# A change to a kernel

A Trainium2 kernel in raw Bass. Each change is traced through the code before it is run; then its result is given, and at the end why.

## The inputs

From the reference program:

~~~python
kernel_name = 'mk_cond_resid_d2_seqx_r4_488e15'
~~~

The reference program's inputs, by name, type and shape:

~~~text
x: float32 [4, 512, 256]
cond_1024: float32 [4, 256]
L0_cond_base_up: float32 [256, 256]
L0_cond_base_down: float32 [256, 256]
L0_cond_ln_gamma: float32 [256]
L0_cond_ln_beta: float32 [256]
L0_cond_W1: float32 [256, 256]
L0_cond_bias1: float32 [256]
L0_cond_W2: float32 [256, 8192]
L0_cond_bias2: float32 [8192]
L1_cond_Wx: float32 [256, 256]
L1_cond_Wh: float32 [256, 256]
L1_cond_b: float32 [256]
~~~

## The kernel

This version passes the check below. Parts that the changes do not touch are left out, as marked.

~~~python
from contextlib import ExitStack
import concourse.bass as bass
from concourse import mybir
F32 = mybir.dt.float32
BF16 = mybir.dt.bfloat16
ALU = mybir.AluOpType
ACT = mybir.ActivationFunctionType
AX = mybir.AxisListType
P = 128
RANK = 8
LN_EPS = 1e-5
TS = 16
PAIR = 2 * TS
NPART = 3
def adaptive_lowrank_then_recurrence(nc, x, cond, base_up, base_down, ln_gamma, ln_beta, W1, bias1, W2,
                                     bias2, Wx, Wh, b_rnn, out):
    B, T, D = x.shape
    K2 = D // P
    NTYPE = 4
    A1, B1, A2, B2 = range(NTYPE)
    Q = B * RANK
    WCOL = D * RANK
    CH = 512
    NCH = WCOL // CH
    HC = CH // 2
    NTT = T // P
    NTILE = T // TS
    NPAIR = NTILE // 2
    RING = 2 * PAIR
    TC = TS * B
    DH = HC // RANK
    W = 52
    BL = PAIR
    NBL = T // BL
    T0 = 2 * BL
    WARM = 16
    assert B * PAIR == P
    assert Q == 32 and K2 == 2 and D == 256 and T == 512 and NCH == 4
    with ExitStack() as ctx:
        def sb(name, shape, dt=F32):
            return ctx.enter_context(nc.sbuf_tensor(name, shape, dt))
        def sem(name):
            return ctx.enter_context(nc.semaphore(name))
        bank = [ctx.enter_context(nc.psum_tensor(f"bank{i}", [P, 512], F32)) for i in range(8)]
        cond_sb = sb("cond_sb", [B, D])
        gamma_sb = sb("gamma_sb", [B, D])
        beta_sb = sb("beta_sb", [B, D])
        w1_sb = sb("w1_sb", [P, K2, D])
# ... lines 49 to 55 stand in the diff
        wh_sb = sb("wh_sb", [P, K2, D])
        b_rows = sb("b_rows", [NPART, D])
        zeros = sb("zeros", [P, P])
        ident = sb("ident", [P, P])
        sel3 = sb("sel3", [P, P // RANK, RANK])
        rmask = sb("rmask", [P, RANK])
        bmask = sb("bmask", [P, B])
        qmask = sb("qmask", [P, NCH])
        quadrant = sb("quadrant", [NCH, NCH, Q])
        ones = sb("ones", [P, TC // 2], BF16)
# ... lines 66 to 69 left out
        cn = sb("cn", [B, D])
        eps_sb = sb("eps_sb", [B, 1])
        cT = sb("cT", [P, K2, B])
        gT = sb("gT", [P, K2, B])
        gRep = sb("gRep", [P, K2, B, RANK])
        wmul = sb("wmul", [P, 2, HC])
        fac = [sb(f"fac{j}", [P, 2, DH]) for j in range(NTYPE)]
        a2T = sb("a2T", [P, K2, NCH, Q])
        b1T = sb("b1T", [P, K2, NCH, Q])
        b2d = sb("b2d", [P, D])
        a1d = sb("a1d", [P, D])
        upT = sb("upT", [P, K2, D])
        xT = sb("xT", [P, K2, B, T])
        u0_sb = sb("u0_sb", [P, B, T0])
        v0_sb = sb("v0_sb", [P, B, BL])
        mid0 = sb("mid0", [P, K2, B, T0])
        u_sb = sb("u_sb", [P, B, BL])
        v_sb = sb("v_sb", [P, B, BL])
# ... lines 88 to 101 stand in the diff
        l_ring = sb("l_ring", [P, K2, 2, W], BF16)
        y_sb = sb("y_sb", [P, K2, B, PAIR])
        o_sb = sb("o_sb", [P, D])
        h_hi = h_ring[:].bitcast(BF16).rearrange("p k s (b w) -> p k s b w", w=2)[:, :, :, :, 1]
        h_start_hi = h_start[:].bitcast(BF16).rearrange("p k (b w) -> p k b w", w=2)[:, :, :, 1]
        r_hi = r_ring[:].bitcast(BF16).rearrange("p k s (b w) -> p k s b w", w=2)[:, :, :, :, 1]
        ld_cond = sem("ld_cond")
        ld_gb = sem("ld_gb")
# ... lines 110 to 117 stand in the diff
        ld_b = sem("ld_b")
        ld_wx = sem("ld_wx")
        ld_wh = sem("ld_wh")
        const_ready = sem("const_ready")
        pool_step = sem("pool_step")
        dve_step = sem("dve_step")
        quadrant_ready = sem("quadrant_ready")
        var_ready = sem("var_ready")
        std_ready = sem("std_ready")
        cn_ready = sem("cn_ready")
        condT_ready = sem("condT_ready")
        cT_psum = sem("cT_psum")
        cT_ready = sem("cT_ready")
        hpre_ready = sem("hpre_ready")
        g_ready = sem("g_ready")
        grep_ready = sem("grep_ready")
        tr_ready = sem("tr_ready")
        tr_moved = sem("tr_moved")
        upT_psum = sem("upT_psum")
        upT_ready = sem("upT_ready")
        w_ready = [sem(f"w_ready{j}") for j in range(NTYPE)]
        fac_ready = [sem(f"fac_ready{j}") for j in range(NTYPE)]
        b2d_ready = sem("b2d_ready")
        a1d_ready = sem("a1d_ready")
        a2T_psum = sem("a2T_psum")
# ... lines 143 to 153 left out
        x2_next = sem("x2_next")
        rows_psum = sem("rows_psum")
        rows_moved = sem("rows_moved")
        fu_psum = sem("fu_psum")
        fu_ready = sem("fu_ready")
        fmid_psum = sem("fmid_psum")
        fmid_ready = sem("fmid_ready")
        fv_psum = sem("fv_psum")
        fv_ready = sem("fv_ready")
# ... lines 163 to 175 stand in the diff
        z_ready = sem("z_ready")
        y_ready = sem("y_ready")
        yT_ready = sem("yT_ready")
# ... lines 179 to 191 stand in the diff
            return h_start[:, k] if pair == 0 and s == 0 else h_ring[:, k, slot(pair, s - 1)]
        def state_hi_before(pair, s, k):
            return h_start_hi[:, k] if pair == 0 and s == 0 else h_hi[:, k, slot(pair, s - 1)]
        SUMS, TURN, ROWS = 3, 4, 5
        FILL, TURN_ROWS = 10, 12
        U, DOWN, DOWN_U, V, UP, UP_V = range(6)
        DOWN_STEPS = {0: (U, 0, 0), 1: (U, 0, 1), 2: (DOWN, 0, 0), 3: (DOWN, 0, 1), 4: (DOWN, 1, 0), 5: (DOWN, 1, 1),
# ... lines 199 to 205 stand in the diff
            return blk if blk < NBL else None
        def product_of(tile, i):
            if block_of(tile) is None:
                return None
            return (DOWN_STEPS if tile % 2 else UP_STEPS).get(i)
        def unit_of(u):
            return 1 + u // B, u % B
        def zbank(p, q, m):
            return bank[4 * p + 2 * q + m]
        def free_bank(tile, r):
            return bank[4 * (1 - tile % 2) + r]
        def fill_out(tile, r):
            return free_bank(tile, 1 + r)[:, P:2 * P]
        def rows_out(tile):
            return free_bank(tile, 3)[:, 2 * P:4 * P]
        def more_rows_out(h):
            return free_bank(0, h)[:, 2 * P:4 * P]
        def over_pairs(body):
            for pair in range(NPAIR):
                body(pair, pair == 0, pair == NPAIR - 1)
        @block.sync
# ... lines 227 to 249 stand in the diff
                sp.wait_ge(o_ready, done_pair + 1)
                sp.dma_start(out[:, PAIR * done_pair:PAIR * (done_pair + 1), :], o_sb[:]).then_inc(out_done, 16)
            def output(pair, first, last):
                if not first:
                    write_pair(pair - 1)
                if last:
                    write_pair(pair)
            over_pairs(output)
            sp.wait_ge(out_done, 16 * NPAIR)
        @block.gpsimd
        def _(pool):
# ... lines 261 to 265 left out
            nc.gpsimd.affine_select(out=ident[:], in_=zeros[:], compare_op=ALU.not_equal, fill=1.0, base=0,
# ... lines 267 to 272 left out
            nc.gpsimd.tensor_copy(quadrant[:], ident[0:NCH, 0:NCH].unsqueeze(2).broadcast_to(
                [NCH, NCH, Q])).then_inc(quadrant_ready, 1)
# ... lines 275 to 279 left out
            def parts(src, dst):
                then_wait(nc.gpsimd.tensor_copy(dst[0][:], src[:]))
                then_wait(nc.gpsimd.tensor_tensor(wres[:, 0], src[:], dst[0][:], ALU.subtract))
                then_wait(nc.gpsimd.tensor_copy(dst[1][:], wres[:, 0]))
                then_wait(nc.gpsimd.tensor_tensor(wres[:, 1], wres[:, 0], dst[1][:], ALU.subtract))
                return nc.gpsimd.tensor_copy(dst[2][:], wres[:, 1])
# ... lines 286 to 288 left out
            nc.gpsimd.memset(h_ring[:, :, 0:TS, B:W], 0.0).then_inc(pad_ready, 1)
            pool.wait_ge(ld_b, 16)
            then_wait(nc.gpsimd.tensor_copy(b_part[:, 0], b_rows[:]))
            then_wait(nc.gpsimd.tensor_tensor(b_res[:, 0], b_rows[:], b_part[:, 0], ALU.subtract))
            then_wait(nc.gpsimd.tensor_copy(b_part[:, 1], b_res[:, 0]))
            then_wait(nc.gpsimd.tensor_tensor(b_res[:, 1], b_res[:, 0], b_part[:, 1], ALU.subtract))
            row = ident[0:NPART, 0:NPART]
            then_wait(nc.gpsimd.tensor_scalar(b3[:, 0], b_part[:, 0], row[:, 0:1], None, ALU.mult))
            then_wait(nc.gpsimd.tensor_scalar(b3[:, 1], b_part[:, 1], row[:, 1:2], None, ALU.mult))
            then_wait(nc.gpsimd.tensor_scalar(b3[:, 2], b_res[:, 1], row[:, 2:3], None, ALU.mult))
            then_wait(nc.gpsimd.tensor_tensor(b3[:, 0], b3[:, 0], b3[:, 1], ALU.add))
# ... lines 300 to 317 stand in the diff
            nc.scalar.preload_act_table(ACT.Gelu)
# ... lines 319 to 331 stand in the diff
            nc.scalar.copy(upT[:].rearrange("p k n -> p (k n)"), bank[7][:]).then_inc(upT_ready, 1)
            for m in range(K2):
                act.wait_ge(mid_psum, m + 1)
                nc.scalar.activation(mid0[:, m].rearrange("p b t -> p (b t)"), bank[4 + m][:, 0:B * T0],
# ... lines 336 to 346 stand in the diff
                    act.wait_ge(out_done, 16 * done_pair)
                nc.scalar.copy(o_sb[:], zbank(1, 0, 0)[:, D:2 * D]).then_inc(o_ready, 1)
            def fill_mid(tile, m):
                act.wait_ge(fmid_psum, K2 * (block_of(tile) - 2) + m + 1)
                nc.scalar.activation(mid[:, m].rearrange("p b t -> p (b t)"), fill_out(tile, 1 + m), ACT.Gelu).then_inc(
                    fmid_ready, 1)
            def fill_more_rows(h):
                act.wait_ge(rows_psum, h + 1)
                nc.scalar.copy(xT[:, :, 2 * h:2 * h + 2, T0:P],
                               more_rows_out(h).rearrange("p (k b t) -> p k b t", k=K2, b=2)).then_inc(rows_moved, 1)
            def fill_rows(tile):
                n, b = unit_of(tile)
                act.wait_ge(rows_psum, tile + 3)
                nc.scalar.copy(xT[:, :, b, P * n:P * (n + 1)],
                               rows_out(tile).rearrange("p (k t) -> p k t", k=K2)).then_inc(rows_moved, 1)
            def states(pair, first, last):
                for s in range(PAIR):
                    tile, i = 2 * pair + s // TS, s % TS
                    for m in range(K2):
# ... lines 366 to 382 stand in the diff
                        fill_more_rows(i - 5)
                    if i in (7, 8) and tile % 2 == 1 and block_of(tile):
                        fill_mid(tile, i - 7)
                    if tile < NUNIT and i == TURN_ROWS:
                        fill_rows(tile)
                if last:
                    move_rows(pair)
            over_pairs(states)
        @block.vector
        def _(dve):
# ... lines 393 to 402 left out
            then_wait(nc.vector.tensor_scalar(cn[:], cond_sb[:], mv[:, 0:1], rstd[:], ALU.subtract, ALU.mult))
            dve.wait_ge(ld_gb, 32)
            then_wait(nc.vector.tensor_tensor(cn[:], cn[:], gamma_sb[:], ALU.mult))
            nc.vector.tensor_tensor(cn[:], cn[:], beta_sb[:], ALU.add).then_inc(cn_ready, 1)
            dve.wait_ge(const_ready, 4)
            nc.vector.tensor_reduce(rmask[:], sel3[:].rearrange("p q r -> p r q"), AX.X, ALU.add)
            nc.vector.tensor_reduce(qmask[:], ident[:].rearrange("p (e q) -> p e q", q=Q), AX.X, ALU.add)
            then_wait(nc.vector.tensor_reduce(bmask[:], sel3[:].rearrange("p (j b) r -> p b j r", b=B), AX.XY,
                                              ALU.add))
            dve.wait_ge(cT_psum, 1)
            nc.vector.tensor_copy(cT[:].rearrange("p k b -> p (k b)"),
                                  bank[2][:, 0:K2 * B]).then_inc(cT_ready, 1)
            dve.wait_ge(g_ready, 2)
            nc.vector.tensor_copy(gRep[:], gT[:].unsqueeze(3).broadcast_to([P, K2, B, RANK])).then_inc(grep_ready, 1)
            def keep_rank(j, c):
                dve.wait_ge(w_ready[j], c + 1)
                tmp = wmul[:, c].rearrange("p (d r) -> p d r", r=RANK)
                then_wait(nc.vector.tensor_tensor(
                    tmp, wbank(j, c).rearrange("p (d r) -> p d r", r=RANK),
                    rmask[:].unsqueeze(1).broadcast_to([P, DH, RANK]), ALU.mult))
                nc.vector.tensor_reduce(fac[j][:, c], tmp, AX.X, ALU.add).then_inc(fac_ready[j], 1)
                dve.wait_ge(fac_ready[j], c + 1)
            def spread(dst, j, c):
                return nc.vector.tensor_tensor(dst[:, P * c:P * (c + 1)].rearrange("p (e n) -> p e n", e=NCH),
                                               fac[j][:, c].unsqueeze(1).broadcast_to([P, NCH, DH]),
                                               qmask[:].unsqueeze(2).broadcast_to([P, NCH, DH]), ALU.mult)
            def make_x2(n, t0, t1):
                return nc.vector.scalar_tensor_tensor(
                    out=x2T[:, n].rearrange("p (t b) -> p b t", b=B)[:, :, t0:t1], in0=xT[:, n, :, t0:t1], scalar=2.0,
                    in1=bank[4 + n][:, 0:B * BL].rearrange("p (b t) -> p b t", b=B)[:, :, t0:t1], op0=ALU.mult, op1=ALU.add)
            def residue(pair, s):
                q = s % 2
                for k in range(K2):
                    dve.wait_ge(h_ready, 2 * PAIR * pair + 2 * s + k + 1)
                    nc.vector.tensor_tensor(r_ring[:, k, q, 0:B], state_before(pair, s, k)[:, 0:B],
                                            state_hi_before(pair, s, k)[:, 0:B], ALU.subtract).then_inc(r_ready, 1)
                for k in range(K2):
                    dve.wait_ge(r_ready, 2 * PAIR * pair + 2 * s + k + 1)
                    nc.vector.tensor_tensor(l_ring[:, k, q, 0:B], r_ring[:, k, q, 0:B], r_hi[:, k, q, 0:B],
                                            ALU.subtract).then_inc(l_ready, 1)
            keep_rank(A2, 0)
            keep_rank(A2, 1)
            dve.wait_ge(a2T_psum, 2)
            nc.vector.tensor_copy(a2T[:, 1], turned(1)).then_inc(a2T_ready, 1)
            keep_rank(B2, 0)
            spread(b2d, B2, 0).then_inc(b2d_ready, 1)
            dve.wait_ge(u_psum, 1)
            nc.vector.tensor_tensor(u0_sb[:], bank[6][:, 0:B * T0].rearrange("p (b t) -> p b t", b=B),
                                    bmask[:].unsqueeze(2).broadcast_to([P, B, T0]), ALU.mult).then_inc(u_ready, 1)
            keep_rank(B2, 1)
            spread(b2d, B2, 1).then_inc(b2d_ready, 1)
            residue(0, 0)
            keep_rank(B1, 0)
            keep_rank(B1, 1)
            dve.wait_ge(b1T_psum, 2)
            nc.vector.tensor_copy(b1T[:, 1], turned(1)).then_inc(b1T_ready, 1)
            dve.wait_ge(v0_psum, 1)
            nc.vector.tensor_tensor(v0_sb[:], bank[6][:, 0:B * BL].rearrange("p (b t) -> p b t", b=B),
                                    bmask[:].unsqueeze(2).broadcast_to([P, B, BL]), ALU.mult).then_inc(v0_ready, 1)
            for n in range(K2):
                keep_rank(A1, n)
                spread(a1d, A1, n).then_inc(a1d_ready, 1)
                dve.wait_ge(up_psum, n + 1)
# ... lines 466 to 481 stand in the diff
                        x2T[:, k, bass.ds(col0, TC)].rearrange("p (t b) -> p b t", b=B),
                        h_ring[:, k, slot(in_pair, TS * p):slot(in_pair, TS * p) + TS, 0:B].rearrange("p t b -> p b t"), ALU.add)
                last.then_inc(y_ready, 1)
            def fill_factor(tile):
                blk = block_of(tile)
                if tile % 2:
                    dve.wait_ge(fu_psum, blk - 1)
# ... lines 489 to 494 left out
            def fill_x2(tile, n):
                blk = block_of(tile)
                t0 = BL * blk
                dve.wait_ge(fup_psum, K2 * (blk - 1) + n + 1)
                nc.vector.scalar_tensor_tensor(
                    out=x2T[:, n].rearrange("p (t b) -> p b t", b=B)[:, :, t0:t0 + BL], in0=xT[:, n, :, t0:t0 + BL],
                    scalar=2.0, in1=fill_out(tile, 1 + n).rearrange("p (b t) -> p b t", b=B), op0=ALU.mult,
                    op1=ALU.add).then_inc(x2_fill, 1)
            def residues(pair, first, last):
                for s in range(PAIR):
# ... lines 505 to 515 stand in the diff
                        output_sum(0, PAIR * pair * B, pair)
                    if i == 4 and block_of(tile):
                        fill_factor(tile)
                    if i in (9, 10) and tile % 2 == 0 and block_of(tile):
                        fill_x2(tile, i - 9)
                if last:
                    dve.wait_ge(h_ready, 2 * PAIR * (pair + 1) + 2)
                    output_sum(1, (PAIR * pair + TS) * B, pair)
            over_pairs(residues)
        @block.tensor
# ... lines 526 to 566 stand in the diff
                        last = nc.tensor.matmul(bank[7 - c][Q * e:Q * (e + 1), P:2 * P].rearrange("p (e q) -> p e q", q=Q),
                                                fac[j][:, c],
                                                ident[:, Q * e:Q * (e + 1)].unsqueeze(1).broadcast_to([P, NCH, Q]),
                                                start=True, stop=True)
                    last.then_inc(done, 1)
            def base_up_product(n, k):
                nc.tensor.matmul(columns(bank[4 + n][:, 0:B * BL]), upT[:, k, P * n:P * (n + 1)], mid0[:, k, :, 0:BL],
                                 start=(k == 0), stop=False, skip_group_check=True)
            def v0_product(k):
                ins = nc.tensor.matmul(columns(bank[6][:, 0:B * BL]), b1T[:, k].rearrange("p e q -> p (e q)"),
                                       mid0[:, k, :, 0:BL], start=(k == 0), stop=(k == K2 - 1))
                if k == K2 - 1:
                    ins.then_inc(v0_psum, 1)
# ... lines 580 to 602 stand in the diff
                for k in range(K2):
# ... lines 604 to 633 stand in the diff
                                           up_sb[:, i % K2, P * (i // K2):P * (i // K2 + 1)], ident[:])
            last.then_inc(upT_psum, 1)
            pe.wait_ge(u_ready, 1)
            for m in range(K2):
# ... lines 638 to 672 stand in the diff
                    if not (isinstance(done_pair, int) and done_pair == 0):
                        pe.wait_ge(o_ready, done_pair)
                nc.tensor.transpose(zbank(1, 0, 0)[:, D + P * n:D + P * (n + 1)],
                                    y_sb[:, n].rearrange("p b t -> p (b t)"), ident[:]).then_inc(yT_ready, 1)
            def fill_product(tile, what, c, k):
                blk = block_of(tile)
                t0 = BL * blk
                if what == U:
# ... lines 681 to 684 left out
                    ins = nc.tensor.matmul(columns(fill_out(tile, 0)), a2T[:, k].rearrange("p e q -> p (e q)"),
                                           xT[:, k, :, t0:t0 + BL], start=(k == 0), stop=(k == K2 - 1))
                    if k == K2 - 1:
                        ins.then_inc(fu_psum, 1)
                if what == DOWN:
                    nc.tensor.matmul(columns(fill_out(tile, 1 + c)), down_sb[:, k, P * c:P * (c + 1)],
                                     xT[:, k, :, t0:t0 + BL], start=(k == 0), stop=False)
# ... lines 692 to 698 left out
                if what == V:
                    if k == 0 and blk == 1:
                        pe.wait_ge(x2_next, 1)
# ... lines 702 to 707 left out
                if what == UP:
                    nc.tensor.matmul(columns(fill_out(tile, 1 + c)), upT[:, k, P * c:P * (c + 1)], rhs, start=(k == 0),
                                     stop=False)
                if what == UP_V:
                    if c == 0:
                        pe.wait_ge(fv_ready, blk)
                    nc.tensor.matmul(columns(fill_out(tile, 1 + c)), a1d[:, P * c:P * (c + 1)], v_sb[:], start=False,
# ... lines 715 to 734 stand in the diff
                p, q = s // TS, s % 2
                col0 = B * (s % TS // 2)
                done = 2 * PAIR * pair + 2 * s
                closes = not (pair == 0 and s == 0)
                def product(part, k, m, rhs, stop=False):
                    n = B if stop else W
                    return nc.tensor.matmul(zbank(p, q, m)[:, col0:col0 + n], whp[part][:, k, P * m:P * (m + 1)],
                                            rhs[:, 0:n], start=False, stop=stop, skip_group_check=True)
                for k in range(K2):
                    pe.wait_ge(h_ready, done + k + 1)
                    for m in range(K2):
                        for part in range(NPART):
# ... lines 747 to 758 left out
                if closes:
                    ins.then_inc(z_ready, 1)
# ... lines 761 to 764 left out
                if closes:
                    ins.then_inc(z_ready, 1)
            def recurrence(pair, first, last):
                for s in range(PAIR):
                    p = s // TS
                    tile, i = 2 * pair + p, s % TS
                    if first and s == TS + 1:
                        pe.wait_ge(pad_ready, 5)
                    if not (first and s == 0):
# ... lines 774 to 784 stand in the diff
                        turn_more_rows(i - 4)
                    if made := product_of(tile, i):
# ... lines 787 to 805 stand in the diff
            pe.wait_ge(whp_ready, 1)
            pe.wait_ge(pad_ready, 4)
            for m in range(K2):
                bias_start(0, 0, m)
            state_products(0, 0)
            pe.wait_ge(b1T_ready, 2)
# ... lines 812 to 832 stand in the diff
        "L0_cond_W1", "L0_cond_bias1", "L0_cond_W2", "L0_cond_bias2", "L1_cond_Wx", "L1_cond_Wh", "L1_cond_b"]
def kernel(**inputs):
    import numpy as _np
    import concourse.bacc as _bacc
    from concourse import mybir as _mybir
    from concourse.bass_utils import run_bass_kernel_spmd as _run
# ... lines 839 to 849 left out
~~~

## The check

Each version is built for the chip and then run in the instruction-level simulator with its race detector on. The run must end, and the outputs must be finite and agree with the reference within bounds. A version can fail by a data race, a semaphore race, a deadlock, NaN or inf, wrong values, a read of memory that it has not written, or a refusal by the build. The simulator fills memory that was never written with NaN and refuses most reads of bytes that still belong to an earlier tile.

## Change 1, to the kernel above

~~~diff
--- before.py
+++ after.py
@@ -49,7 +49,9 @@
         bias1_sb = sb("bias1_sb", [1, D])
         bias2_sb = sb("bias2_sb", [NCH, NTYPE, 2, HC])
         w2_sb = sb("w2_sb", [P, K2, NTYPE, WCOL])
-        x_sb = sb("x_sb", [P, B, NTT, D])
+        xa_sb = sb("xa_sb", [B * T0 // 4, 4, D])
+        xb_sb = sb("xb_sb", [2 * T0, B // 2, D])
+        x_sb = sb("x_sb", [P, B, NTT - 1, D])
         up_sb = sb("up_sb", [P, K2, D])
         down_sb = sb("down_sb", [P, K2, D])
         wx_sb = sb("wx_sb", [P, K2, D])
@@ -88,14 +90,11 @@
         mid = sb("mid", [P, K2, B, BL])
         x2T = sb("x2T", [P, K2, T * B])
         whp = [sb(f"whp{i}", [P, K2, D], BF16) for i in range(NPART)]
-        wxp = [sb(f"wxp{i}", [P, K2, D], BF16) for i in range(NPART)]
         wres = sb("wres", [P, 2, K2, D])
         b_part = sb("b_part", [NPART, 2, D], BF16)
         b_res = sb("b_res", [NPART, 2, D])
         b3 = sb("b3", [NPART, NPART, D])
         b3h = sb("b3h", [P, D], BF16)
-        xp = [sb(f"xp{i}", [P, K2, TC], BF16) for i in range(NPART)]
-        x_res = sb("x_res", [P, K2, TC])
         h_ring = sb("h_ring", [P, K2, RING, W])
         h_start = sb("h_start", [P, K2, W])
         r_ring = sb("r_ring", [P, K2, 2, W])
@@ -110,8 +109,9 @@
         ld_w1 = sem("ld_w1")
         ld_bias1 = sem("ld_bias1")
         ld_bias2 = sem("ld_bias2")
-        ld_x = [sem(f"ld_x{n}") for n in range(NTT)]
-        ld_x_more = sem("ld_x_more")
+        ld_xa = sem("ld_xa")
+        ld_xb = sem("ld_xb")
+        ld_x = [sem(f"ld_x{n}") for n in range(1, NTT)]
         ld_down = sem("ld_down")
         ld_up = sem("ld_up")
         ld_w2 = [[[sem(f"ld_w2_{j}_{c}_{k}") for k in range(K2)] for c in range(2)] for j in range(NTYPE)]
@@ -163,13 +163,8 @@
         fup_psum = sem("fup_psum")
         x2_fill = sem("x2_fill")
         whp_ready = sem("whp_ready")
-        wxp_ready = sem("wxp_ready")
         bp_ready = sem("bp_ready")
         pad_ready = sem("pad_ready")
-        xp1_ready = sem("xp1_ready")
-        xr_ready = sem("xr_ready")
-        xp2_ready = sem("xp2_ready")
-        xp3_ready = sem("xp3_ready")
         h_ready = sem("h_ready")
         r_ready = sem("r_ready")
         l_ready = sem("l_ready")
@@ -179,13 +174,14 @@
         o_ready = sem("o_ready")
         out_done = sem("out_done")
         block = ctx.enter_context(nc.Block())
-        PLACE = {A2: 0, B2: 2, B1: 0, A1: 2}
+        PLACE = {A2: (0, 0), B2: (2, 0), B1: (0, HC), A1: (2, HC)}
         def wbank(j, c):
-            return bank[PLACE[j] + c][:, 0:HC]
+            first, col = PLACE[j]
+            return bank[first + c][:, col:col + HC]
         def turned(c):
             return bank[7 - c][:, P:2 * P].rearrange("p (e q) -> p e q", q=Q)
         def hpre(m):
-            return (bank[7], bank[3])[m][:, D + B * m:D + B * (m + 1)]
+            return bank[7 - m][:, D + B * m:D + B * (m + 1)]
         def slot(pair, s):
             return (PAIR * pair + s) % RING
         def state_before(pair, s, k):
@@ -199,7 +195,7 @@
                       6: (DOWN_U, 0, 0), 7: (DOWN_U, 1, 0)}
         UP_STEPS = {0: (V, 0, 0), 1: (V, 0, 1), 2: (UP, 0, 0), 3: (UP, 0, 1), 6: (UP, 1, 0), 7: (UP, 1, 1),
                     8: (UP_V, 0, 0), 9: (UP_V, 1, 0)}
-        INPUTS = (11, 11, 0, 11, 10, 9)
+        INPUT_STEPS = {10: (0, 0), 11: (0, 1), 13: (1, 0), 14: (1, 1)}
         NUNIT = B * (NTT - 1)
         def block_of(tile):
             blk = (tile + 3) // 2 if tile % 2 else tile // 2 + 1
@@ -227,23 +223,27 @@
         def _(sp):
             w2v = W2.rearrange("(k p) (j n) -> k p j n", p=P, j=NTYPE)
             def load_x(n):
-                sp.dma_start(x_sb[:, :, n], x[:, P * n:P * (n + 1)].rearrange("b p d -> p b d")).then_inc(ld_x[n], 16)
+                sp.dma_start(x_sb[:, :, n - 1], x[:, P * n:P * (n + 1)].rearrange("b p d -> p b d")).then_inc(
+                    ld_x[n - 1], 16)
             def load_w2(j):
                 for c in range(2):
                     for k in range(K2):
                         sp.dma_start(w2_sb[:, k, j, 2 * CH * c:2 * CH * (c + 1)],
                                      w2v[k, :, j, 2 * CH * c:2 * CH * (c + 1)]).then_inc(ld_w2[j][c][k], 16)
-            sp.dma_start(x_sb[0:T0, :, 0], x[:, 0:T0].rearrange("b p d -> p b d")).then_inc(ld_x[0], 16)
             sp.dma_start(w1_sb[:], W1.rearrange("(k p) n -> p k n", p=P)).then_inc(ld_w1, 16)
+            load_w2(A2)
+            for b in range(B):
+                sp.dma_start(xa_sb[T0 // 4 * b:T0 // 4 * (b + 1)], x[b, 0:T0].rearrange("(q r) d -> q r d", r=4)).then_inc(
+                    ld_xa, 16)
             sp.dma_start(down_sb[:], base_down.rearrange("(k p) n -> p k n", p=P)).then_inc(ld_down, 16)
-            load_w2(A2)
             load_w2(B2)
             sp.dma_start(wh_sb[:], Wh.rearrange("(k p) n -> p k n", p=P)).then_inc(ld_wh, 16)
             sp.dma_start(up_sb[:], base_up.rearrange("(k p) n -> p k n", p=P)).then_inc(ld_up, 16)
             load_w2(B1)
+            load_w2(A1)
             sp.dma_start(wx_sb[:], Wx.rearrange("(k p) n -> p k n", p=P)).then_inc(ld_wx, 16)
-            load_w2(A1)
-            sp.dma_start(x_sb[T0:P, :, 0], x[:, T0:P].rearrange("b p d -> p b d")).then_inc(ld_x_more, 16)
+            for b in range(B):
+                sp.dma_start(xb_sb[T0 * (b % 2):T0 * (b % 2 + 1), b // 2], x[b, T0:P]).then_inc(ld_xb, 16)
             for n in range(1, NTT):
                 load_x(n)
             def write_pair(done_pair):
@@ -300,18 +300,15 @@
             nc.gpsimd.tensor_tensor(b3h[0:NPART], b3[:, 0], b3[:, 2], ALU.add).then_inc(bp_ready, 1)
             pool.wait_ge(ld_wh, 16)
             parts(wh_sb, whp).then_inc(whp_ready, 1)
-            pool.wait_ge(whp_ready, 1)
-            pool.wait_ge(ld_wx, 16)
-            parts(wx_sb, wxp).then_inc(wxp_ready, 1)
             nc.gpsimd.memset(h_ring[:, :, TS:RING, B:W], 0.0).then_inc(pad_ready, 1)
         @block.scalar
         def _(act):
             act.dma_start(cond_sb[:], cond).then_inc(ld_cond, 16)
+            act.dma_start(bias2_sb[:], bias2.rearrange("(j c e n) -> e j c n", j=NTYPE, c=2, n=HC)).then_inc(ld_bias2, 16)
             act.dma_start(gamma_sb[:], ln_gamma.partition_broadcast(B)).then_inc(ld_gb, 16)
             act.dma_start(beta_sb[:], ln_beta.partition_broadcast(B)).then_inc(ld_gb, 16)
             act.dma_start(bias1_sb[:], bias1.rearrange("(o n) -> o n", o=1)).then_inc(ld_bias1, 16)
             act.dma_start(b_rows[:], b_rnn.partition_broadcast(NPART)).then_inc(ld_b, 16)
-            act.dma_start(bias2_sb[:], bias2.rearrange("(j c e n) -> e j c n", j=NTYPE, c=2, n=HC)).then_inc(ld_bias2, 16)
             act.wait_ge(const_ready, 4)
             act.wait_ge(var_ready, 1)
             nc.scalar.activation(std[:], mv[:, 1:2], ACT.Sqrt, bias=eps_sb[:]).then_inc(std_ready, 1)
@@ -319,13 +316,13 @@
             act.wait_ge(condT_ready, 1)
             for m in range(K2):
                 nc.scalar.copy(h_start[:, m, 0:B], bank[7][:, B * m:B * (m + 1)]).then_inc(h_ready, 1)
+            for m in range(K2):
+                act.wait_ge(hpre_ready, m + 1)
+                nc.scalar.activation(gT[:, m, :], hpre(m), ACT.Gelu).then_inc(g_ready, 1)
             for k in range(K2):
                 act.wait_ge(tr_ready, k + 1)
-                nc.scalar.copy(xT[:, k, :, 0:T0], bank[6 - k][:, 0:B * T0].rearrange("p (b t) -> p b t", b=B)).then_inc(
-                    tr_moved, 1)
-            for m in range(K2):
-                act.wait_ge(hpre_ready, m + 1)
-                nc.scalar.activation(gT[:, m, :], hpre(m), ACT.Gelu).then_inc(g_ready, 1)
+                nc.scalar.copy(xT[:, k, :, 0:T0].rearrange("p b (q r) -> p r b q", r=4),
+                               bank[6 + k][:, 0:B * T0].rearrange("p (r b q) -> p r b q", r=4, b=B)).then_inc(tr_moved, 1)
             act.wait_ge(a2T_psum, 1)
             nc.scalar.copy(a2T[:, 0], turned(0)).then_inc(a2T_ready, 1)
             act.wait_ge(upT_psum, 1)
@@ -336,11 +333,6 @@
                                      ACT.Gelu).then_inc(mid_ready, 1)
             act.wait_ge(b1T_psum, 1)
             nc.scalar.copy(b1T[:, 0], turned(0)).then_inc(b1T_ready, 1)
-            def x_part1(col0):
-                nc.scalar.copy(xp[0][:], x2T[:, :, bass.ds(col0, TC)]).then_inc(xp1_ready, 1)
-            def x_part2(tile_no):
-                act.wait_ge(xr_ready, tile_no)
-                nc.scalar.copy(xp[1][:], x_res[:]).then_inc(xp2_ready, 1)
             def move_rows(done_pair):
                 act.wait_ge(yT_ready, K2 * (done_pair + 1))
                 if not (isinstance(done_pair, int) and done_pair == 0):
@@ -366,17 +358,8 @@
                         act.wait_ge(z_ready, 2 * PAIR * pair + 2 * s + m + 1)
                         zt = zbank(s // TS, s % 2, m)[:, B * (s % TS // 2):B * (s % TS // 2 + 1)]
                         nc.scalar.activation(h_ring[:, m, slot(pair, s), 0:B], zt, ACT.Tanh).then_inc(h_ready, 1)
-                    if not (last and s >= TS):
-                        if i == 0:
-                            if tile == 0:
-                                act.wait_ge(x2_next, K2)
-                            if tile % 2 == 1:
-                                act.wait_ge(x2_fill, K2 * ((tile + 1) // 2))
-                            if tile > 2:
-                                act.wait_ge(y_ready, tile - 2)
-                            x_part1((PAIR * pair + TS * (s // TS + 1)) * B)
-                        if i == 1:
-                            x_part2(tile + 1)
+                    if not (last and s >= TS) and i == 0 and tile > 2:
+                        act.wait_ge(y_ready, tile - 2)
                     if s == ROWS and not first:
                         move_rows(pair - 1)
                     if tile == 0 and i in (5, 6):
@@ -466,16 +449,12 @@
                 make_x2(n, 0, TS).then_inc(x2_first, 1)
             for n in (1, 0):
                 make_x2(n, TS, BL).then_inc(x2_next, 1)
-            def x_res1(tile_no, col0):
-                dve.wait_ge(xp1_ready, tile_no)
-                nc.vector.tensor_tensor(x_res[:], x2T[:, :, bass.ds(col0, TC)], xp[0][:],
-                                        ALU.subtract).then_inc(xr_ready, 1)
-            def x_part3(tile_no):
-                dve.wait_ge(xp2_ready, tile_no)
-                nc.vector.tensor_tensor(xp[2][:], x_res[:], xp[1][:], ALU.subtract).then_inc(xp3_ready, 1)
             def output_sum(p, col0, in_pair):
                 if p == 0 and not (isinstance(in_pair, int) and in_pair == 0):
                     dve.wait_ge(yT_ready, K2 * in_pair)
+                tile = 2 * in_pair + p
+                if tile > 1:
+                    dve.wait_ge(x2_fill, K2 * (tile // 2))
                 for k in range(K2):
                     last = nc.vector.tensor_tensor(
                         y_sb[:, k, :, TS * p:TS * (p + 1)],
@@ -505,11 +484,6 @@
                     tile, i = 2 * pair + s // TS, s % TS
                     if not (first and s == 0):
                         residue(pair, s)
-                    if not (last and s >= TS):
-                        if i == 1:
-                            x_res1(tile + 1, (PAIR * pair + TS * (s // TS + 1)) * B)
-                        if i == 2:
-                            x_part3(tile + 1)
                     if s == SUMS and not first:
                         output_sum(1, (PAIR * pair - TS) * B, pair - 1)
                     if s == TS + SUMS:
@@ -526,41 +500,42 @@
         def _(pe):
             zeros_h = zeros[:].bitcast(BF16)
             pe.wait_ge(pool_step, 1)
-            def keep_busy(n, spare=0):
+            def keep_busy(n, spare=4, first=False):
                 for _ in range(n):
-                    nc.tensor.matmul(bank[spare][:, D:2 * D], zeros_h[:, 0:P], zeros_h[:, 0:D], start=True, stop=True,
+                    nc.tensor.matmul(bank[spare][:, D:2 * D], zeros_h[:, 0:P], zeros_h[:, 0:D], start=first, stop=first,
                                      skip_group_check=True)
-            keep_busy(WARM)
+            keep_busy(WARM, first=True)
             pe.wait_ge(const_ready, 4)
             pe.wait_ge(ld_cond, 16)
             for k in range(K2):
                 last = nc.tensor.transpose(bank[7][:, B * k:B * (k + 1)], cond_sb[:, P * k:P * (k + 1)],
                                            ident[0:B, 0:B])
             last.then_inc(condT_ready, 1)
-            keep_busy(12)
             def bias_product(j, c):
                 nc.tensor.matmul(wbank(j, c), quadrant[:].rearrange("e i q -> e (i q)"),
-                                 bias2_sb[:, j, c], start=True, stop=False, skip_group_check=True)
+                                 bias2_sb[:, j, c], start=(j in (A2, B2)), stop=False, skip_group_check=True)
             def columns(ps, b=B):
                 return ps.rearrange("p (b t) -> p b t", b=b)
             def first_transposes(k):
-                for b in range(B):
-                    last = nc.tensor.transpose(bank[6 - k][:, T0 * b:T0 * (b + 1)], x_sb[0:T0, b, 0, P * k:P * (k + 1)],
-                                               ident[0:T0, 0:T0])
+                for r in range(4):
+                    last = nc.tensor.transpose(bank[6 + k][:, T0 * r:T0 * (r + 1)], xa_sb[:, r, P * k:P * (k + 1)],
+                                               ident[0:B * T0 // 4, 0:B * T0 // 4])
                 last.then_inc(tr_ready, 1)
             def base_down_product(m, k):
                 pe.wait_ge(tr_moved, k + 1)
                 nc.tensor.matmul(columns(bank[4 + m][:, 0:B * T0]), down_sb[:, k, P * m:P * (m + 1)], xT[:, k, :, 0:T0],
                                  start=(k == 0), stop=False, skip_group_check=True)
+            def w_half_products(j, c, k):
+                pe.wait_ge(ld_w2[j][c][k], 16)
+                for e in range(NCH):
+                    last = nc.tensor.matmul(wbank(j, c)[Q * e:Q * (e + 1), :], gRep[:, k].rearrange("p b r -> p (b r)"),
+                                            w2_sb[:, k, j, HC * (NCH * c + e):HC * (NCH * c + e + 1)], start=False,
+                                            stop=(k == K2 - 1), skip_group_check=True)
+                if k == K2 - 1:
+                    last.then_inc(w_ready[j], 1)
             def w_products(j, c):
                 for k in range(K2):
-                    pe.wait_ge(ld_w2[j][c][k], 16)
-                    for e in range(NCH):
-                        last = nc.tensor.matmul(wbank(j, c)[Q * e:Q * (e + 1), :],
-                                                gRep[:, k].rearrange("p b r -> p (b r)"),
-                                                w2_sb[:, k, j, HC * (NCH * c + e):HC * (NCH * c + e + 1)], start=False,
-                                                stop=(k == K2 - 1), skip_group_check=True)
-                last.then_inc(w_ready[j], 1)
+                    w_half_products(j, c, k)
             def turn_factor(j, done):
                 for c in range(2):
                     for e in range(NCH):
@@ -580,23 +555,22 @@
             def a1_first_product(n):
                 nc.tensor.matmul(columns(bank[4 + n][:, 0:B * BL]), a1d[:, P * n:P * (n + 1)], v0_sb[:], start=False,
                                  stop=True, skip_group_check=True).then_inc(up_psum, 1)
-            pe.wait_ge(ld_x[0], 16)
-            first_transposes(0)
-            first_transposes(1)
-            keep_busy(4)
+            pe.wait_ge(ld_bias2, 16)
+            pe.wait_ge(quadrant_ready, 1)
+            for j in (A2, B2):
+                for c in range(2):
+                    bias_product(j, c)
+            pe.wait_ge(cn_ready, 1)
+            for k in range(K2):
+                last = nc.tensor.transpose(bank[5][:, D + B * k:D + B * (k + 1)], cn[:, P * k:P * (k + 1)],
+                                           ident[0:B, 0:B])
+            last.then_inc(cT_psum, 1)
+            bias_product(B1, 0)
             pe.wait_ge(ld_bias1, 16)
             pe.wait_ge(h_ready, 2)
             for m in range(K2):
                 nc.tensor.matmul(hpre(m), bias1_sb[:, P * m:P * (m + 1)], ident[0:1, 0:1].broadcast_to([1, B]),
                                  start=True, stop=False, skip_group_check=True)
-            pe.wait_ge(cn_ready, 1)
-            for k in range(K2):
-                last = nc.tensor.transpose(bank[2][:, B * k:B * (k + 1)], cn[:, P * k:P * (k + 1)],
-                                           ident[0:B, 0:B])
-            last.then_inc(cT_psum, 1)
-            keep_busy(4)
-            pe.wait_ge(ld_down, 16)
-            base_down_product(0, 0)
             pe.wait_ge(ld_w1, 16)
             pe.wait_ge(cT_ready, 1)
             for m in range(K2):
@@ -604,30 +578,31 @@
                     last = nc.tensor.matmul(hpre(m), w1_sb[:, k, P * m:P * (m + 1)], cT[:, k, :], start=False,
                                             stop=(k == K2 - 1), skip_group_check=True)
                 last.then_inc(hpre_ready, 1)
-            base_down_product(0, 1)
-            for k in range(K2):
-                base_down_product(1, k)
-            pe.wait_ge(ld_bias2, 16)
-            pe.wait_ge(quadrant_ready, 1)
+            bias_product(B1, 1)
             for c in range(2):
-                bias_product(A2, c)
+                bias_product(A1, c)
             pe.wait_ge(grep_ready, 1)
-            w_products(A2, 0)
-            bias_product(B2, 0)
-            w_products(A2, 1)
-            bias_product(B2, 1)
-            keep_busy(4, 7)
-            w_products(B2, 0)
+            for c in range(2):
+                w_products(A2, c)
+            pe.wait_ge(ld_xa, 16 * B)
+            first_transposes(0)
+            first_transposes(1)
+            keep_busy(2)
+            pe.wait_ge(ld_down, 16)
+            for m in range(K2):
+                base_down_product(m, 0)
             pe.wait_ge(fac_ready[A2], 2)
             turn_factor(A2, a2T_psum)
-            for c in range(2):
-                bias_product(B1, c)
+            for m in range(K2):
+                base_down_product(m, 1)
+            w_products(B2, 0)
             pe.wait_ge(a2T_ready, 2)
             for k in range(K2):
                 last = nc.tensor.matmul(columns(bank[6][:, 0:B * T0]), a2T[:, k].rearrange("p e q -> p (e q)"),
                                         xT[:, k, :, 0:T0], start=(k == 0), stop=(k == K2 - 1))
             last.then_inc(u_psum, 1)
             w_products(B2, 1)
+            keep_busy(4)
             pe.wait_ge(ld_up, 16)
             for i in range(K2 * K2):
                 last = nc.tensor.transpose(bank[7][:, P * i:P * (i + 1)],
@@ -638,35 +613,20 @@
                 pe.wait_ge(b2d_ready, m + 1)
                 nc.tensor.matmul(columns(bank[4 + m][:, 0:B * T0]), b2d[:, P * m:P * (m + 1)], u0_sb[:], start=False,
                                  stop=True, skip_group_check=True).then_inc(mid_psum, 1)
-                keep_busy(4, 6)
+                keep_busy(3, 6)
             w_products(B1, 0)
-            for c in range(2):
-                bias_product(A1, c)
             pe.wait_ge(upT_ready, 1)
             for n in range(K2):
                 for k in range(K2):
                     pe.wait_ge(mid_ready, max(n, k) + 1)
                     base_up_product(n, k)
-            w_products(B1, 1)
-            keep_busy(7, 7)
-            PAIRS6 = [(0, 0), (1, 0), (2, 0), (0, 1), (1, 1), (0, 2)]
             def bias_start(p, q, m):
                 nc.tensor.matmul(zbank(p, q, m)[:, 0:TC // 2], b3h[:, P * m:P * (m + 1)], ones[:], start=True, stop=False,
                                  skip_group_check=True)
-            def first_input_product(q, m, k):
-                rhs = x2T[:, k, 0:TC].rearrange("p (t q b) -> p t q b", q=2, b=B)[:, :, q, :]
-                return nc.tensor.matmul(zbank(0, q, m)[:, 0:TC // 2], wx_sb[:, k, P * m:P * (m + 1)], rhs, start=False,
-                                        stop=False, skip_group_check=True)
-            def input_product(p, n):
-                q, m, i = n // 26, n // 13 % K2, n % 13
-                zb = zbank(p, q, m)[:, 0:TC // 2]
-                if i == 0:
-                    bias_start(p, q, m)
-                else:
-                    k, (w, v) = (i - 1) // 6, PAIRS6[(i - 1) % 6]
-                    rhs = xp[v][:, k].rearrange("p (t q b) -> p t q b", q=2, b=B)[:, :, q, :]
-                    nc.tensor.matmul(zb, wxp[w][:, k, P * m:P * (m + 1)], rhs, start=False, stop=False,
-                                     skip_group_check=True)
+            def input_product(tile, q, m, k):
+                rhs = x2T[:, k, TC * tile:TC * (tile + 1)].rearrange("p (t q b) -> p t q b", q=2, b=B)[:, :, q, :]
+                return nc.tensor.matmul(zbank(tile % 2, q, m)[:, 0:TC // 2], wx_sb[:, k, P * m:P * (m + 1)], rhs,
+                                        start=False, stop=False, skip_group_check=True)
             def output_transpose(done_pair, n):
                 if n == 0:
                     pe.wait_ge(y_ready, 2 * done_pair + 2)
@@ -715,20 +675,18 @@
                                      stop=True).then_inc(fup_psum, 1)
             def turn_more_rows(h):
                 if h == 0:
-                    pe.wait_ge(ld_x_more, 16)
+                    pe.wait_ge(ld_xb, 16 * B)
                     pe.wait_ge(x2_next, 2)
                 for k in range(K2):
-                    for b in range(2):
-                        e = 2 * k + b
-                        last = nc.tensor.transpose(more_rows_out(h)[:, T0 * e:T0 * (e + 1)],
-                                                   x_sb[T0:P, 2 * h + b, 0, P * k:P * (k + 1)], ident[T0:P, T0:P])
+                    last = nc.tensor.transpose(more_rows_out(h)[:, P * k:P * (k + 1)], xb_sb[:, h, P * k:P * (k + 1)],
+                                               ident[:])
                 last.then_inc(rows_psum, 1)
             def turn_rows(tile):
                 n, b = unit_of(tile)
                 if b == 0:
-                    pe.wait_ge(ld_x[n], 16)
+                    pe.wait_ge(ld_x[n - 1], 16)
                 for k in range(K2):
-                    last = nc.tensor.transpose(rows_out(tile)[:, P * k:P * (k + 1)], x_sb[:, b, n, P * k:P * (k + 1)],
+                    last = nc.tensor.transpose(rows_out(tile)[:, P * k:P * (k + 1)], x_sb[:, b, n - 1, P * k:P * (k + 1)],
                                                ident[:])
                 last.then_inc(rows_psum, 1)
             def state_products(pair, s):
@@ -774,11 +732,9 @@
                         state_products(pair, s)
                     else:
                         for m in range(K2):
-                            first_input_product(0, m, 1).then_inc(z_ready, 1)
-                        first_input_product(1, 0, 1)
-                        bias_start(0, 1, 1)
-                        for k in range(K2):
-                            first_input_product(1, 1, k)
+                            input_product(0, 0, m, 1).then_inc(z_ready, 1)
+                        for m in range(K2):
+                            input_product(0, 1, m, 1)
                     if TURN <= s < TURN + K2 and not first:
                         output_transpose(pair - 1, s - TURN)
                     if tile == 0 and i in (4, 5):
@@ -787,19 +743,22 @@
                         fill_product(tile, *made)
                     if tile < NUNIT and i == TURN_ROWS:
                         turn_rows(tile)
-                    if i >= FILL and not (last and p == 1):
+                    if i in INPUT_STEPS and not (last and p == 1):
                         if i == FILL:
-                            pe.wait_ge(xp3_ready, tile + 1)
+                            if tile % 2:
+                                pe.wait_ge(x2_fill, K2 * ((tile + 1) // 2))
                             if p == 0 and not first:
                                 pe.wait_ge(o_ready, pair)
-                            if tile == 0:
-                                pe.wait_ge(wxp_ready, 1)
-                        e = i - FILL
-                        for n in range(sum(INPUTS[:e]), sum(INPUTS[:e + 1])):
-                            input_product(1 - p, n)
+                        q, m = INPUT_STEPS[i]
+                        bias_start(1 - p, q, m)
+                        for k in range(K2):
+                            input_product(tile + 1, q, m, k)
                 if last:
                     for n in range(K2):
                         output_transpose(pair, n)
+            keep_busy(3, 6)
+            w_products(B1, 1)
+            keep_busy(8, 6)
             pe.wait_ge(fac_ready[B1], 2)
             turn_factor(B1, b1T_psum)
             pe.wait_ge(bp_ready, 1)
@@ -812,21 +771,23 @@
             for k in range(K2):
                 v0_product(k)
             w_products(A1, 0)
-            keep_busy(6, 7)
+            w_half_products(A1, 1, 0)
+            keep_busy(5, 7)
             pe.wait_ge(v0_ready, 1)
             pe.wait_ge(a1d_ready, 1)
             a1_first_product(0)
-            w_products(A1, 1)
+            w_half_products(A1, 1, 1)
+            bias_start(0, 1, 0)
             pe.wait_ge(ld_wx, 16)
             pe.wait_ge(x2_first, 1)
             for m in range(K2):
-                first_input_product(0, m, 0)
-            bias_start(0, 1, 0)
-            first_input_product(1, 0, 0)
-            keep_busy(8, 7)
+                input_product(0, 0, m, 0)
+            input_product(0, 1, 0, 0)
+            keep_busy(2, 7)
             pe.wait_ge(a1d_ready, 2)
             a1_first_product(1)
-            keep_busy(3, 7)
+            bias_start(0, 1, 1)
+            input_product(0, 1, 1, 0)
             pe.wait_ge(x2_first, K2)
             over_pairs(recurrence)
 _INS = ["x", "cond_1024", "L0_cond_base_up", "L0_cond_base_down", "L0_cond_ln_gamma", "L0_cond_ln_beta",
~~~

### Trace

**Step 1. The hunks in order.**
- Buffers: `x_sb` loses chunk 0. New `xa_sb` is [64, 4, 256] and new `xb_sb` is [128, 2, 256]. `wxp`, `xp` and `x_res` go.
- Semaphores: `ld_xa` and `ld_xb` are new, `ld_x` has 3 entries, and the `xp*`, `xr` and `wxp` semaphores go.
- `PLACE`: A2 and B1 share banks 0, 1 (columns 0:256 and 256:512), while B2 and A1 share banks 2, 3. `hpre(m)` becomes `bank[7 - m]`.
- `INPUT_STEPS` replaces `INPUTS`.
- Sync: load order, plus four DMAs each into `xa_sb` and `xb_sb`.
- Pool: the `wxp` split goes.
- Scalar: the bias2 load moves earlier, `gT` now precedes the xT copies, and those read `bank[6 + k]`. The x-part copies go.
- Vector: `x_res1` and `x_part3` go, and `output_sum` gains a wait on `x2_fill`.
- Tensor: warm-up matmuls, biases first, `cn` transposes into bank 5, reordered products, direct fp32 input products.

**Step 2. New loads.** T0 = 64, so `xa_sb[16*b:16*(b+1)]` takes x[b, 0:64] as 16 groups of 4 rows. Four DMAs increment `ld_xa` to 64, and `pe.wait_ge(ld_xa, 16 * B)` waits for 64, which is the full count. `xb_sb` partitions 0:64 and 64:128 take b even and odd, slot b//2; `ld_xb` also reaches 64. Partition steps use dim 0 only.

A transpose of `xa_sb[:, r, ...]` gives columns (b, q) for each r. The copy views them as `(r b q)` and writes `(q r)` time, so the indices match. For `xb_sb[:, h]`, the columns for each k are (b 0..1, t 0..63), matching the reader's `(k b t)`. `load_x` indexes n-1 throughout, as does `turn_rows`.

**Step 3. Warm-up and flags.** `keep_busy(WARM, first=True)` sets bits on bank 4 columns 256:512. Later calls add zeros or overwrite with zeros and clear no group's bits. The later `keep_busy(..., 6)` and `keep_busy(5, 7)` also use start=False. Can they hurt `hpre` in banks 6 and 7? They come after `grep_ready`, hence after `gT` was read.

**Step 4. Shared weight banks.** Bias A2 and B2 use start=True on all 128 partitions of banks 0..3, clearing the bits of the whole bank. B1 and A1 biases use start=False at columns 256:512, where the bits are clear, so they overwrite. The PSUM page of the Trainium skill states that a matmul without the first flag overwrites where the bit is clear. The order on TensorE is A2, B2, then B1, A1, so the flags hold.

**Step 5. The `cn` transposes.** The new lines are `nc.tensor.transpose(bank[5][:, D + B * k:D + B * (k + 1)], cn[...], ident[0:B, 0:B])`, then `last.then_inc(cT_psum, 1)`. Thus columns 256:264 of bank 5 hold the normalised condition. Who reads them? The Vector block waits `dve.wait_ge(cT_psum, 1)` and runs `nc.vector.tensor_copy(cT[:].rearrange("p k b -> p (k b)"), bank[2][:, 0:K2 * B])`.

Is that line altered by some hunk? The Vector hunks begin at old line 466; the preceding hunk goes from -366/+358 and shrinks by 9, giving -466/+449. The offsets agree, so no hunk lies between. The copy still reads bank 2, columns 0:8.

**Step 6. What bank 2 holds then.** `PLACE[B2] = (2, 0)`, so `wbank(B2, 0)` is `bank[2][:, 0:256]`. `bias_product(B2, 0)` is issued before the `cn` transposes and writes all 128 partitions, since `quadrant` viewed as `e (i q)` has 4*32 = 128 columns. TensorE matmuls complete in program order, so `cT_psum` follows that write.

The read is therefore of written memory, neither NaN nor out of bounds. Between `cT_psum` and `cT_ready` TensorE writes bank 0 (`bias_product(B1, 0)`) and banks 7, 6 (`hpre`), then waits `cT_ready`. So there is no collision on bank 2, and A1's bias comes later.

`cT` receives eight columns of the B2 bias. `hpre` becomes W1 times those numbers plus bias1, `gT` is its Gelu, and `gRep` feeds every `w_products`. All four low-rank factors are wrong on every schedule, while staying finite. The condition reaches the adapters by no other printed path; only `h_start` still gets the raw condition.

**Step 7. Transposes against `turn_factor`.** `first_transposes(1)` fills bank 7 columns 0:256, and ScalarE copies them out with the second `tr_moved`. TensorE then runs `base_down_product(m, 0)`, waiting `tr_moved` >= 1, then `fac_ready[A2]` >= 2, then `turn_factor(A2, ...)`, whose c = 0 writes `bank[7][.., P:2P]`. The wait for `tr_moved` >= 2 stands only in `base_down_product(m, 1)`, after it.

Does `fac_ready[A2]` imply the second copy? It comes from `keep_rank` on VectorE, fed by `w_ready` and with no wait on ScalarE's copy, so nothing orders the overwrite after that read. In practice the copy covers 256 columns while TensorE runs two base products of 256 columns, so it may be over in time. This is a second fault, dependent on timing.

**Step 8. Rest of the start.** `u` writes bank 6 after `a2T_ready` 2; the upT transposes write bank 7 after the same wait. `w_products(B1, 0)` writes bank 0 after `fac_ready[A2]` 2, so VectorE has left that bank. `w_products(A1, 0)` follows `b2d_ready` 2, which follows `keep_rank(B2, ·)`. Both close.

**Step 9. Recurrence.** `INPUT_STEPS` has 10, 11, 13, 14, and FILL = 10 is among them. At tile 0 the products read x2T columns 64:128, that is times 16:32, written by `make_x2(n, TS, BL)`. `turn_more_rows(0)` waits `x2_next` 2 at step 4, closing that. At tile 1 the wait is `x2_fill` 2; at tile 29 it is 30; tile 31 makes none. All operands of `input_product` are fp32, in SBUF.

For `output_sum`, tile 2 waits `x2_fill` 2 and tile 31 waits 30, which block 15 supplies. The `y_ready` wait in `states` still guards slots of `h_ring`. No cycle appears.

**Step 10. Weighing.** Two faults remain. The stale `bank[2]` operand gives a wrong `cT` on every schedule; the bank 7 overwrite in step 7 is possible and depends on how ScalarE runs against TensorE. The certain one ranks first. The forecast is a run that ends with finite outputs differing from the reference, with a race report on bank 7 as the chief alternative.

Verdict before the run: it gives wrong values (chance of passing: 3 in 100).

### Result

The version failed with a data race.

~~~text
PsumBankConflict: PSUM bank conflict (core 0): Activation READ(bank7) and the earlier PE WRITE(bank7) both use PSUM bank 7, partitions 0-31, and nothing orders them: the earlier instruction is PE instruction #63 and engine Activation is only synchronized with PE instructions through #58.
Prior Instruction I-6895 :  PE Matmult wait:S[fac_ready2]>=2 out=[dt.float32@bank7_set+128:[[512, 32], [1, 128]]] in=[dt.float32@ident_set:[[128, 128], [0, 4], [1, 32]], dt.float32@fac2_set:[[64, 128], [1, 32]]] start_tensor_calc=True stop_tensor_calc=True tile_size=(128, 32) tile_position=(0, 0) 
Current Instruction I-187 : ACT TensorCopy wait:S[tr_ready]>=2 out=[dt.float32@xT_set+2048:[[4096, 128], [1, 4], [512, 4], [4, 16]]] in=[dt.float32@bank7_set:[[512, 128], [1, 256]]]  update:S[tr_moved]++1
~~~

## Trying a fix

Step 7 found this: PE #63, turning `fac2` into bank 7 column 128 after `fac_ready2` >= 2, is unordered with Activation's 256-column read, synchronised with PE through #58. `turn_factor(A2, a2T_psum)` needs `tr_moved` 2 first. Step 6's stale `bank[2]` read needs bank 5.

~~~diff
--- before.py
+++ after.py
@@ -395,5 +395,5 @@
             dve.wait_ge(cT_psum, 1)
             nc.vector.tensor_copy(cT[:].rearrange("p k b -> p (k b)"),
-                                  bank[2][:, 0:K2 * B]).then_inc(cT_ready, 1)
+                                  bank[5][:, D:D + K2 * B]).then_inc(cT_ready, 1)
             dve.wait_ge(g_ready, 2)
             nc.vector.tensor_copy(gRep[:], gT[:].unsqueeze(3).broadcast_to([P, K2, B, RANK])).then_inc(grep_ready, 1)
@@ -593,4 +593,5 @@
                 base_down_product(m, 0)
             pe.wait_ge(fac_ready[A2], 2)
+            pe.wait_ge(tr_moved, K2)
             turn_factor(A2, a2T_psum)
             for m in range(K2):
~~~

Both ScalarE copies now finish before TensorE turns A2 into banks 7 and 6. Those copies need only `tr_ready`, which precedes the wait, so no cycle forms. The `cT` copy reads the eight columns that the `cn` transposes wrote, and TensorE leaves bank 5 alone until `cT_ready`. Hazards at the later `turn_factor(B1, b1T_psum)` and in the recurrence are closed by printed waits. A third fault hidden by the early stop is the remaining risk. Chance of passing: 86 in 100.

The patched version passed the check.

The run confirms the two edits together, neither alone; the patched version was not run on a chip. The wait cures the fault, giving up only overlap of the second row copy with `turn_factor`. Moving the k = 1 `base_down_product` loop ahead would also serve. The forecast's "need only `tr_ready`" is false: ScalarE's `gT` activations come first, needing `hpre_ready`, already incremented. Its "closed by printed waits" rests partly on left-out recurrence lines.

## Why change 1 failed

The deciding rule is in the message and the PSUM page of the Trainium skill: accesses of two engines to one bank and quadrant must be ordered. Before the change the row copies read banks 6 and 5, and `tr_moved` had reached 2 before `turn_factor`. On hardware an overlap could raise `PSUM_COLLISION` and give wrong data. For `cT` the rule is that a consumer must move with its producer.

The trace in hindsight. Step 7 found the reported pair and the missing wait. Step 10 went wrong: "The certain one ranks first". It assumed that wrong values, because certain, would be met before a hazard it called timing-dependent. The race detector judges order, not elapsed time, and the `tr_moved` wait is missing on every schedule. The conflict stops the run during start-up, while wrong values need a finished run and a comparison. Step 7's remark that the copy "may be over in time" was therefore beside the point for this check.

Steps 5 and 6 hold by the code: the `cT` copy was left on `bank[2]`. Its effect on the output was not run, and the passing run of the patched version, which has both edits, does not test it alone. Step 6's "no collision on bank 2" holds, because TensorE waits for `cT_ready` before going on to A1's bias.

To carry over. When a reorder moves a PSUM write ahead of the wait that covered an earlier read of that bank, compare the semaphore count reached at the write with the count that the read gives. Under a race detector rank a missing order before wrong values, however short the window looks.
